# A change to a kernel

A Trainium2 kernel in Tile for eight cores. Each change is traced through the code before it is run; then its result is given, and at the end why.

## The inputs

From the reference program:

~~~python
kernel_name = 'mk_perceiver_d1_seqx_r8_101271'
~~~

The reference program's inputs, by name, type and shape, before any split over the cores:

~~~text
x: bfloat16 [2, 128, 256]
ctx_2048: bfloat16 [2, 2048, 256]
L0_xattn_Wq: bfloat16 [256, 256]
L0_xattn_Wk: bfloat16 [256, 256]
L0_xattn_Wv: bfloat16 [256, 256]
L0_attn_W_qkv: bfloat16 [256, 768]
L0_attn_b_qkv: bfloat16 [768]
L0_attn_W_out: bfloat16 [256, 256]
L0_attn_b_out: bfloat16 [256]
L0_ffn_gate_w: bfloat16 [64, 256]
L0_ffn_w_gate_up: bfloat16 [64, 352, 256]
L0_ffn_w_down: bfloat16 [64, 256, 176]
L0_ffn_ws_gate_up: bfloat16 [704, 256]
L0_ffn_ws_down: bfloat16 [256, 352]
~~~

## The kernel

This version passes the check below.

~~~python
import math
import concourse.bass as bass
from concourse import mybir
from concourse.bass import MemoryType
from concourse.masks import make_identity
from contextlib import ExitStack
BF = mybir.dt.bfloat16
F32 = mybir.dt.float32
ACT = mybir.ActivationFunctionType
ALU = mybir.AluOpType
AX = mybir.AxisListType
ET = mybir.EngineType
HG = ("core_b", "hbm")
ALL8 = ("core_a", "core_b", "hbm")
def input_shard_spec():
    return {
        "x": ("core_a", None, None),
        "ctx_2048": ("core_a", None, None),
        "L0_xattn_Wk": (HG, None),
        "L0_xattn_Wv": (HG, None),
        "L0_attn_W_qkv": (None, HG),
        "L0_attn_b_qkv": (HG,),
        "L0_ffn_w_gate_up": (ALL8, None, None),
        "L0_ffn_w_down": (ALL8, None, None),
        "L0_ffn_ws_down": (None, ALL8),
    }
def bc(ap, axis, n):
    ap = ap.unsqueeze(axis)
    shape = list(ap.shape)
    shape[axis] = n
    return ap.to_broadcast(shape)
def kernel(tc, ins, outs):
    with ExitStack() as es:
        _kernel(tc, ins, outs, es)
def _kernel(tc, ins, outs, es):
    nc = tc.nc
    full = lambda h: h[tuple(slice(None) for _ in h.shape)]
    ins = {n: full(h) for n, h in ins.items()}
    out = full(outs[0])
    x_d, ctx_d = ins["x"], ins["ctx_2048"]
    groups = [list(range(8))]
    cst = es.enter_context(tc.tile_pool(name="cst", bufs=1))
    wrk = es.enter_context(tc.tile_pool(name="wrk", bufs=2))
    region = tc.manual_schedule(engines={ET.PE, ET.Activation, ET.DVE, ET.SP, ET.Pool})
    region.__enter__()
    xs = cst.tile([128, 256], BF, name="xs")
    wkv = cst.tile([128, 256], BF, name="wkv")
    wq = cst.tile([128, 2, 256], BF, name="wq")
    ctx = cst.tile([128, 16, 256], BF, name="ctx")
    starts, chunks = [0, 2, 4, 8, 12], [2, 2, 4, 4, 4]
    def load_ctx(c):
        s, n = starts[c], chunks[c]
        nc.sync.dma_start(
            out=ctx[:, s : s + n, :],
            in_=ctx_d[0, s * 128 : (s + n) * 128, :].rearrange("(p n) d -> p n d", n=n),
        )
    nc.scalar.dma_start(out=wq[:], in_=ins["L0_xattn_Wq"].rearrange("(o p) d -> p o d", p=128))
    nc.scalar.preload_act_table_set("natural_log_exp_and_others")
    nc.sync.dma_start(out=xs[:], in_=x_d[0])
    nc.sync.dma_start(out=wkv[0:64, :], in_=ins["L0_xattn_Wk"])
    nc.sync.dma_start(out=wkv[64:128, :], in_=ins["L0_xattn_Wv"])
    for c in range(5):
        load_ctx(c)
    ps = es.enter_context(tc.tile_pool(name="ps", bufs=1, space=MemoryType.PSUM))
    cnt = [0, 0, 0]
    def bk(b, shape, dt=F32):
        cnt[0] += 1
        return ps.tile(shape, dt, name=f"b{b}_{cnt[0]}", offset=2048 * b, bufs=1)
    def ps_s():
        cnt[1] += 1
        return bk(2 * ((cnt[1] + 1) % 2), [128, 2, 512])
    def ps_tr(shape, dt=BF):
        cnt[2] += 1
        return bk(4 + cnt[2] % 2, shape, dt)
    def ps_pj(shape):
        return bk(6, shape)
    ones = cst.tile([128, 128], BF, name="ones")
    nc.vector.memset(ones[:], 1.0)
    eps5 = cst.tile([128, 1], F32, name="eps5")
    nc.vector.memset(eps5[:], 1e-5)
    eps6 = cst.tile([128, 1], F32, name="eps6")
    nc.vector.memset(eps6[:], 1e-6)
    pid = nc.vector.partition_id()
    grp = pid % 4
    bat = pid // 4
    idf = cst.tile([128, 128], F32, name="idf")
    make_identity(nc, idf[:])
    idb = cst.tile([128, 128], BF, name="idb")
    nc.vector.tensor_copy(idb[:], idf[:])
    acc = bk(7, [128, 2, 128])
    def warm(n):
        for _ in range(n):
            nc.tensor.matmul(
                acc[:, 0, :], lhsT=ones[:], rhs=ones[:], start=True, stop=True, skip_group_check=True
            )
    warm(22)
    wgu_d = ins["L0_ffn_w_gate_up"]
    gu = cst.tile([128, 2, 11, 256], BF, name="gu")
    wd = cst.tile([128, 2, 8, 176], BF, name="wd")
    wqkv = cst.tile([128, 2, 192], BF, name="wqkv")
    wout = cst.tile([64, 4, 256], BF, name="wout")
    bout = cst.tile([128, 256], BF, name="bout")
    brow = cst.tile([1, 192], BF, name="brow")
    gw = cst.tile([64, 256], BF, name="gw")
    sgu = cst.tile([44, 2, 256], BF, name="sgu")
    sd = cst.tile([128, 2, 44], BF, name="sd")
    nc.sync.dma_start(out=wqkv[:], in_=ins["L0_attn_W_qkv"].rearrange("(k p) n -> p k n", p=128))
    nc.sync.dma_start(out=brow[:], in_=ins["L0_attn_b_qkv"].unsqueeze(0))
    for s in range(2):
        nc.sync.dma_start(
            out=gu[:, s], in_=wgu_d[:, s * 176 : (s + 1) * 176, :].rearrange("e (j i) d -> e j i d", i=11)
        )
    nc.sync.dma_start(out=wout[:], in_=ins["L0_attn_W_out"].rearrange("(g p) n -> p g n", p=64))
    nc.sync.dma_start(out=bout[:], in_=ins["L0_attn_b_out"].partition_broadcast(128))
    nc.sync.dma_start(out=gw[:], in_=ins["L0_ffn_gate_w"])
    for hh in range(2):
        nc.sync.dma_start(
            out=wd[:, hh], in_=ins["L0_ffn_w_down"][:, hh * 128 : (hh + 1) * 128, :].rearrange("e p f -> p e f")
        )
    wsg = ins["L0_ffn_ws_gate_up"].rearrange("(s f) d -> f s d", s=2)
    nc.sync.dma_start(out=sgu[:], in_=wsg[bass.ds(nc.sync.partition_id() * 44, 44), :, :])
    nc.sync.dma_start(out=sd[:], in_=ins["L0_ffn_ws_down"].rearrange("(k p) f -> p k f", p=128))
    vaug = cst.tile([128, 16, 8, 32], BF, name="vaug")
    for v in range(4):
        nc.gpsimd.memset(vaug[:, 4 * v : 4 * v + 4], 0.0)
        nc.gpsimd.memset(vaug[:, 4 * v : 4 * v + 4, :, 8:9], 1.0)
    vs = cst.tile([128, 4, 17], BF, name="vs")
    mpad = cst.tile([128, 4, 32], BF, name="mpad")
    wqk = cst.tile([128, 2, 2, 4, 32], BF, name="wqk")
    bpad = cst.tile([1, 2, 4, 32], BF, name="bpad")
    qmask = cst.tile([128, 4], F32, name="qmask")
    nc.vector.tensor_reduce(
        qmask[:], idf[:].rearrange("p (c h d) -> p h c d", c=4, h=4), axis=AX.XY, op=ALU.add
    )
    st1 = wrk.tile([128, 6], F32, name="st1")
    mv1 = wrk.tile([128, 2], F32, name="mv1")
    nc.vector.bn_stats(st1[:], xs[:])
    nc.vector.bn_aggr(mv1[:], st1[:])
    xc = wrk.tile([128, 256], BF, name="xc")
    nc.vector.tensor_scalar(xc[:], xs[:], mv1[:, 0:1], None, op0=ALU.subtract)
    epsq = wrk.tile([128, 1], F32, name="epsq")
    nc.vector.tensor_scalar(epsq[:], mv1[:, 1:2], 1e-5, 1e-6, op0=ALU.add, op1=ALU.mult)
    def cp(eng, o, i):
        nc.vector.tensor_copy(o, i) if eng == "v" else nc.scalar.copy(o, i)
    kT = cst.tile([128, 8, 128], BF, name="kT")
    U = [dict() for _ in range(5)]
    def stepA(u, eng="v"):
        s, n = starts[u], chunks[u]
        ptr = ps_tr([128, n, 2, 128])
        for t in range(n):
            for k in range(2):
                nc.tensor.transpose(ptr[:, t, k, :], ctx[:, s + t, k * 128 : (k + 1) * 128], idb[:])
        cT = wrk.tile([128, 4, 2, 128], BF, name="cT")
        nc.vector.tensor_copy(cT[:, 0:n], ptr[:])
        U[u]["cT"] = cT
    def stepB(u, pk):
        n, cT = chunks[u], U[u]["cT"]
        for t in range(n):
            for k in range(2):
                nc.tensor.matmul(pk[:, t, :], lhsT=cT[:, t, k, :], rhs=wkvT[:, k, :], start=(k == 0), stop=(k == 1))
        U[u]["pk"] = pk
    def kview(t, n, s):
        return t.rearrange("p n (h d s) -> p (n h) d s", h=8, s=2)[:, :, :, s]
    def stepB2(u):
        n = chunks[u]
        kv = wrk.tile([128, 4, 128], BF, name="kv")
        nc.vector.tensor_copy(kv[:, 0:n], U[u]["pk"][:, 0:n])
        U[u]["kv"] = kv
    def stepC(u):
        s, n = starts[u], chunks[u]
        kv = U[u]["kv"][:, 0:n]
        ksq = wrk.tile([128, 32, 8], F32, name="ksq")
        nc.gpsimd.tensor_tensor(ksq[:, 0 : 8 * n], kview(kv, n, 0), kview(kv, n, 0), op=ALU.mult)
        nc.gpsimd.tensor_copy(vaug[:, s : s + n, :, 0:8].rearrange("p n h d -> p (n h) d"), kview(kv, n, 1))
        U[u]["ksq"] = ksq
    def stepD(u):
        n = chunks[u]
        ssk = wrk.tile([128, 32], F32, name="ssk", bufs=5)
        nc.vector.tensor_reduce(ssk[:, 0 : 8 * n], U[u]["ksq"][:, 0 : 8 * n], axis=AX.X, op=ALU.add)
        U[u]["ssk"] = ssk
    def stepE(u):
        m = 8 * chunks[u]
        lnk = wrk.tile([128, 32], F32, name="lnk")
        nc.scalar.activation(lnk[:, 0:m], U[u]["ssk"][:, 0:m], ACT.Ln, bias=eps6[:], scale=0.125)
        rk = wrk.tile([128, 32], F32, name="rk", bufs=5)
        nc.scalar.activation(rk[:, 0:m], lnk[:, 0:m], ACT.Exp, scale=-0.5)
        U[u]["rk"] = rk
    def stepF(u, src):
        m = 8 * chunks[u]
        kh = wrk.tile([128, 32, 8], BF, name="kh", bufs=5)
        nc.vector.tensor_tensor(kh[:, 0:m], src, bc(U[u]["rk"][:, 0:m], 2, 8), op=ALU.mult)
        U[u]["kh"] = kh
    def stepG(u):
        s, n = starts[u], chunks[u]
        pkt = ps_tr([128, n // 2, 128])
        khf = U[u]["kh"][:].rearrange("p a d -> p (a d)")
        for t in range(n // 2):
            nc.tensor.transpose(pkt[:, t, :], khf[:, t * 128 : (t + 1) * 128], idb[:])
        nc.vector.tensor_copy(kT[:, s // 2 : (s + n) // 2, :], pkt[:])
    def lnk(u):
        m = 8 * chunks[u]
        U[u]["lnk"] = wrk.tile([128, 32], F32, name="lnk")
        nc.scalar.activation(U[u]["lnk"][:, 0:m], U[u]["ssk"][:, 0:m], ACT.Ln, bias=eps6[:], scale=0.125)
    def rk(u):
        m = 8 * chunks[u]
        U[u]["rk"] = wrk.tile([128, 32], F32, name="rk", bufs=5)
        nc.scalar.activation(U[u]["rk"][:, 0:m], U[u]["lnk"][:, 0:m], ACT.Exp, scale=-0.5)
    wqT = cst.tile([128, 2, 2, 32], BF, name="wqT")
    pwq = [bk(0, [128, 2, 128], BF), bk(3, [128, 2, 128], BF)]
    for k in range(2):
        for o in range(2):
            nc.tensor.transpose(pwq[k][:, o, :], wq[:, o, k * 128 : (k + 1) * 128], idb[:])
    pxc = bk(1, [128, 2, 128], BF)
    for k in range(2):
        nc.tensor.transpose(pxc[:, k, :], xc[:, k * 128 : (k + 1) * 128], idb[:])
    p = bk(4, [128, 2, 128], BF)
    for k in range(2):
        nc.tensor.transpose(p[:, k, :], wkv[:, k * 128 : (k + 1) * 128], idb[:])
    for k in range(2):
        nc.vector.tensor_copy(wqT[:, k], pwq[k][:, :, bass.ds(grp * 32, 32)])
    xcT = cst.tile([128, 2, 128], BF, name="xcT")
    nc.vector.tensor_copy(xcT[:], pxc[:])
    wkvT = cst.tile([128, 2, 128], BF, name="wkvT")
    nc.scalar.copy(wkvT[:], p[:])
    warm(3)
    pq = bk(1, [128, 64])
    for k in range(2):
        nc.tensor.matmul(
            pq[:], lhsT=xcT[:, k, :], rhs=wqT[:, k].rearrange("p o c -> p (o c)"), start=(k == 0), stop=(k == 1)
        )
    sq = wrk.tile([128, 64], F32, name="sq")
    nc.scalar.activation(sq[:], pq[:], ACT.Square)
    ssq = wrk.tile([128, 8], F32, name="ssq")
    nc.vector.tensor_reduce(ssq[:], sq[:].rearrange("p (h d) -> p h d", d=8), axis=AX.X, op=ALU.add)
    stepA(0)
    lnq = wrk.tile([128, 8], F32, name="lnq")
    nc.scalar.activation(lnq[:], ssq[:], ACT.Ln, bias=epsq[:], scale=0.125)
    rq = wrk.tile([128, 8], F32, name="rq")
    nc.scalar.activation(rq[:], lnq[:], ACT.Exp, scale=-0.5)
    stepA(1)
    warm(3)
    pk0 = bk(2, [128, 2, 128])
    stepB(0, pk0)
    qh = wrk.tile([128, 2, 8, 8], BF, name="qh")
    for c in range(2):
        nc.vector.tensor_tensor(qh[:, c], pq[:].rearrange("p (h d) -> p h d", d=8), bc(rq[:], 2, 8), op=ALU.mult)
    pk1 = bk(6, [128, 2, 128])
    for u, pk in ((0, pk0), (1, pk1)):
        if u:
            stepB(1, pk1)
        ksq_ = wrk.tile([128, 32, 8], F32, name="ksq")
        nc.scalar.activation(ksq_[:, 0:16], kview(pk[:], 2, 0), ACT.Square)
        U[u]["ksq"] = ksq_
        stepD(u)
    pqT = [bk(0, [128, 128], BF), bk(3, [128, 128], BF)]
    for c in range(2):
        nc.tensor.transpose(pqT[c][:], qh[:].rearrange("p c h d -> p (c h d)"), idb[:])
    lnk(0)
    rk(0)
    lnk(1)
    qbd = cst.tile([128, 4, 128], BF, name="qbd")
    qbdf = qbd[:].rearrange("p h q -> p (h q)")
    def mask(h):
        if h % 2 == 0:
            nc.vector.tensor_scalar(qbd[:, h, :], pqT[0][:], qmask[:, h : h + 1], None, op0=ALU.mult)
        else:
            nc.scalar.mul(qbd[:, h, :], pqT[1][:], qmask[:, h : h + 1])
    mask(0)
    mask(1)
    rk(1)
    mask(2)
    mask(3)
    stepF(0, kview(pk0[:], 2, 0))
    nc.scalar.copy(vaug[:, 0:2, :, 0:8].rearrange("p n h d -> p (n h) d"), kview(pk0[:], 2, 1))
    ptr2 = ps_tr([128, 4, 2, 128])
    for i in range(4):
        for k in range(2):
            nc.tensor.transpose(ptr2[:, i, k, :], ctx[:, 4 + i, k * 128 : (k + 1) * 128], idb[:])
    warm(8)
    U[2]["cT"] = wrk.tile([128, 4, 2, 128], BF, name="cT")
    nc.vector.tensor_copy(U[2]["cT"][:, 0:2], ptr2[:, 0:2])
    stepF(1, kview(pk1[:], 2, 0))
    nc.scalar.copy(vaug[:, 2:4, :, 0:8].rearrange("p n h d -> p (n h) d"), kview(pk1[:], 2, 1))
    pkt0 = bk(1, [128, 128], BF)
    nc.tensor.transpose(pkt0[:], U[0]["kh"][:].rearrange("p a d -> p (a d)")[:, 0:128], idb[:])
    nc.vector.tensor_copy(kT[:, 0, :], pkt0[:])
    nc.vector.tensor_copy(U[2]["cT"][:, 2:4], ptr2[:, 2:4])
    sps, pts = {}, {}
    def S(t):
        sp = ps_s()
        for j in range(2):
            r = 64 * (t % 2) + 32 * j
            nc.tensor.matmul(
                sp[:, j, :], lhsT=kT[r : r + 32, t // 2, :], rhs=qbdf[r : r + 32, :], start=True, stop=True,
                tile_position=(r, 0),
            )
        sps[t] = sp
    def E(t):
        pt = wrk.tile([128, 2, 4, 128], BF, name="p", bufs=4)
        nc.scalar.activation(pt[:].rearrange("p j h q -> p j (h q)"), sps[t][:], ACT.Exp, scale=float(8 ** -0.5))
        pts[t] = pt
    def PV(t):
        for j in range(2):
            for h in range(4):
                nc.tensor.matmul(
                    acc[32 * h : 32 * h + 32, j, :], lhsT=vaug[:, t, 4 * j + h, :], rhs=pts[t][:, j, h, :],
                    start=(t == 0 and j == 0), stop=(t == 15), tile_position=(0, 32 * h), skip_group_check=True,
                )
    guT = cst.tile([128, 2, 2, 11, 128], BF, name="guT")
    wdT = cst.tile([128, 12, 256], BF, name="wdT")
    sguT = cst.tile([128, 2, 2, 128], BF, name="sguT")
    nc.gpsimd.memset(sguT[:], 0.0)
    nc.gpsimd.memset(wdT[:, 11, :], 0.0)
    gwT = cst.tile([128, 2, 64], BF, name="gwT")
    wdf = wd[:].rearrange("p h e f -> p h (e f)")
    def trG(s, i0, n, eng):
        p = ps_tr([128, 2, 4, 128])
        for k in range(2):
            for i in range(n):
                nc.tensor.transpose(p[:, k, i, :], gu[:, s, i0 + i, k * 128 : (k + 1) * 128], idb[:])
        cp(eng, guT[:, s, :, i0 : i0 + n, :], p[:, :, 0:n, :])
    held = []
    def trD(i0, n, eng):
        p = ps_tr([128, n, 2, 128])
        for i in range(n):
            for k in range(2):
                nc.tensor.transpose(p[:, i, k, :], wdf[:, k, i0 + i :: 11], idb[:])
        held.append((wdT[:, i0 : i0 + n, :].rearrange("p i (k h) -> p i k h", k=2), p))
        if eng:
            trD_evac(eng)
    def trD_evac(eng):
        o, p = held.pop()
        cp(eng, o, p[:])
    def trS(p):
        psg = p[:, 0:176].rearrange("p (s k f) -> p s k f", s=2, k=2)
        for s in range(2):
            for k in range(2):
                nc.tensor.transpose(psg[:, s, k, :], sgu[:, s, k * 128 : (k + 1) * 128], idb[0:44, 0:44])
        psd = p[0:44, 256:512].rearrange("p (k h) -> p k h", k=2)
        for k in range(2):
            nc.tensor.transpose(psd[:, k, :], sd[:, k, :], idb[:])
        pgw = p[:, 512:640].rearrange("p (k e) -> p k e", k=2)
        for k in range(2):
            nc.tensor.transpose(pgw[:, k, :], gw[:, k * 128 : (k + 1) * 128], idb[0:64, 0:64])
        nc.scalar.copy(sguT[:, :, :, 0:44], psg)
        nc.scalar.copy(wdT[0:44, 11, :].rearrange("p (k h) -> p k h", k=2), psd)
        nc.scalar.copy(gwT[:], pgw)
    def prep(u, step):
        if step == "A":
            stepA(u)
        elif step == "B":
            pk = ps_pj([128, chunks[u], 128])
            stepB(u, pk)
        elif step == "B2":
            stepB2(u)
            stepC(u)
        elif step == "D":
            stepD(u)
        elif step == "E":
            stepE(u)
        elif step == "F":
            stepF(u, kview(U[u]["kv"][:, 0 : chunks[u]], chunks[u], 0))
        elif step == "G":
            stepG(u)
    x1 = cst.tile([128, 8, 64], BF, name="x1")
    def stepAh(u, h, part="pv"):
        s = starts[u] + 2 * h
        if "p" in part:
            ptr = U[u][f"ptr{h}"] = ps_tr([128, 2, 2, 128])
            for t in range(2):
                for k in range(2):
                    nc.tensor.transpose(ptr[:, t, k, :], ctx[:, s + t, k * 128 : (k + 1) * 128], idb[:])
        if "v" in part:
            if h == 0:
                U[u]["cT"] = wrk.tile([128, 4, 2, 128], BF, name="cT")
            nc.vector.tensor_copy(U[u]["cT"][:, 2 * h : 2 * h + 2], U[u][f"ptr{h}"][:])
    def stepBh(u, h):
        if h == 0:
            U[u]["pk"] = bk(6, [128, 4, 128])
        pk, cT = U[u]["pk"], U[u]["cT"]
        for t in (2 * h, 2 * h + 1):
            for k in range(2):
                nc.tensor.matmul(pk[:, t, :], lhsT=cT[:, t, k, :], rhs=wkvT[:, k, :], start=(k == 0), stop=(k == 1))
    def stepV(u, eng):
        s, n = starts[u], chunks[u]
        eng.tensor_copy(
            vaug[:, s : s + n, :, 0:8].rearrange("p n h d -> p (n h) d"), kview(U[u]["kv"][:, 0:n], n, 1)
        )
    def stepC2(u):
        n = chunks[u]
        ksq = wrk.tile([128, 32, 8], F32, name="ksq")
        k_ = kview(U[u]["kv"][:, 0:n], n, 0)
        nc.vector.tensor_tensor(ksq[:, 0 : 8 * n], k_, k_, op=ALU.mult)
        U[u]["ksq"] = ksq
        stepV(u, nc.gpsimd)
    gq = []
    for s_ in range(2):
        for i in range(11):
            gq.append((s_, i))
    def trW(n, eng="v"):
        blks = [gq.pop(0) for _ in range(n)]
        p = ps_tr([128, n, 2, 128])
        for a, (s, i) in enumerate(blks):
            for k in range(2):
                nc.tensor.transpose(p[:, a, k, :], gu[:, s, i, k * 128 : (k + 1) * 128], idb[:])
        if all(b[0] == blks[0][0] for b in blks):
            s, i = blks[0]
            cp(eng, guT[:, s, :, i : i + n, :].rearrange("p k i c -> p i k c"), p[:])
        else:
            for a, (s, i) in enumerate(blks):
                cp(eng, guT[:, s, :, i, :], p[:, a])
    stepG(1)
    S(0)
    U[2]["pk"] = bk(6, [128, 4, 128])
    stepB(2, U[2]["pk"])
    S(1)
    warm(4)
    region.__exit__(None, None, None)
    es.enter_context(tc.manual_schedule(engines={ET.PE, ET.Activation, ET.DVE, ET.SP}))
    def sq2():
        ksq = wrk.tile([128, 32, 8], F32, name="ksq")
        U[2]["kk"] = kk = wrk.tile([128, 32, 8], BF, name="kk")
        nc.vector.tensor_copy(kk[:], kview(U[2]["pk"][:], 4, 0))
        nc.vector.tensor_tensor(ksq[:], kk[:], kk[:], op=ALU.mult)
        U[2]["ksq"] = ksq
        stepD(2)
        nc.vector.tensor_copy(
            vaug[:, 4:8, :, 0:8].rearrange("p n h d -> p (n h) d"), kview(U[2]["pk"][:], 4, 1)
        )
    def slotF(u):
        stepF(u, kview(U[u]["kv"][:], 4, 0))
    def kvsq(u):
        stepB2(u)
        stepC2(u)
        stepD(u)
    pre = {
        2: lambda: stepG(2),
        6: lambda: stepG(3),
        10: lambda: stepG(4),
    }
    post = {
        0: lambda: (sq2(), stepAh(3, 0)),
        1: lambda: (stepE(2), stepF(2, U[2]["kk"][:]), stepAh(3, 1), trW(2)),
        2: lambda: stepBh(3, 0),
        3: lambda: (stepBh(3, 1), kvsq(3), trW(2)),
        5: lambda: (stepAh(4, 0), stepAh(4, 1), stepE(3), slotF(3)),
        7: lambda: (stepBh(4, 0), stepBh(4, 1), kvsq(4)),
        9: lambda: (stepE(4), slotF(4), trW(2), trW(2)),
        11: lambda: (trW(2), trW(2)),
        13: lambda: (trW(2), trW(2), consts()),
        14: lambda: trW(2),
    }
    dr = es.enter_context(tc.tile_pool(name="dr", bufs=1, space=MemoryType.DRAM))
    def norm_check():
        z = wrk.tile([128, 136], F32, name="z")
        c = 0
        for s_, r_, m in [(U[u]["ssk"], U[u]["rk"], 8 * chunks[u]) for u in range(5)] + [(ssq, rq, 8)]:
            nc.gpsimd.tensor_tensor(z[:, c : c + m], s_[:, 0:m], r_[:, 0:m], op=ALU.mult)
            nc.gpsimd.tensor_tensor(z[:, c : c + m], z[:, c : c + m], r_[:, 0:m], op=ALU.mult)
            c += m
        nc.gpsimd.tensor_scalar(z[:], z[:], 16.0, None, op0=ALU.is_gt)
        nc.gpsimd.tensor_tensor(z[:, 0:8], z[:, 0:8], z[:, 128:136], op=ALU.add)
        for m in (64, 32, 16, 8, 4, 2, 1):
            nc.gpsimd.tensor_tensor(z[:, 0:m], z[:, 0:m], z[:, m : 2 * m], op=ALU.add)
        zm = wrk.tile([1, 1], F32, name="zm")
        nc.gpsimd.tensor_reduce(zm[:], z[:, 0:1], axis=AX.C, op=ALU.add)
        bad = wrk.tile([1, 1], mybir.dt.int32, name="bad")
        nc.gpsimd.tensor_scalar(bad[:], zm[:, 0:1], 0.0, None, op0=ALU.is_gt)
        return nc.values_load(bad[:], engines=[ET.Pool], min_val=0, max_val=1)
    xown = cst.tile([128, 2, 32], BF, name="xown")
    selx = cst.tile([128, 16], BF, name="selx")
    def consts():
        nc.vector.tensor_copy(selx[:], idb[:, bass.ds(pid * 16, 16)])
        nc.vector.tensor_copy(xown[:], xs[:].rearrange("p (j c) -> p j c", j=2)[:, :, bass.ds(grp * 32, 32)])
        with nc.allow_low_precision(reason="0/1 mask"):
            nc.vector.tensor_reduce(selr[:], idf[:].rearrange("p (r a) -> p a r", r=8), axis=AX.X, op=ALU.add)
    selr = cst.tile([128, 16], BF, name="selr")
    for t in range(16):
        E(t)
        if t in pre:
            pre[t]()
        if t + 2 < 16:
            S(t + 2)
        if t == 15:
            trW(2)
            PV(15)
        elif t % 2 == 0:
            if t:
                PV(t - 1)
            PV(t)
        if t in post:
            post[t]()
        if t == 10:
            cc1_ctx = tc.collective(replica_groups=groups, shared_outs=[x1[:]], sems=1)
            cc1 = cc1_ctx.__enter__()
            unsafe = norm_check()
            nc.gpsimd.memset(vs[:], 1.0)
            nc.gpsimd.memset(mpad[:], 0.0)
            nc.gpsimd.memset(bpad[:], 0.0)
            w4 = wqkv[:].rearrange("p k (h c) -> p k h c", c=48)
            for s in range(2):
                for k in range(2):
                    nc.gpsimd.tensor_copy(wqk[:, s, k], w4[:, k, :, 16 * s : 16 * s + 32])
            for s in range(2):
                nc.gpsimd.tensor_copy(
                    bpad[:, s, :, 0:16], brow[:].rearrange("p (h c) -> p h c", c=48)[:, :, 16 * s : 16 * s + 16]
                )
    def max_attention():
        g = nc.gpsimd
        qd = dr.tile([64, 128], BF, name="qd")
        md = dr.tile([8, 16, 128], F32, name="md")
        me = dr.tile([8, 128], F32, name="me")
        nd = dr.tile([8, 9, 128], F32, name="nd")
        for o in range(2):
            for h in range(4):
                r = 32 * o + 8 * h
                g.dma_start(out=qd[r : r + 8, :], in_=qbd[r : r + 8, h, :])
        qB = cst.tile([128, 64, 128], BF, name="qB")
        g.dma_start(out=qB[:].rearrange("p c q -> p (c q)"), in_=qd[:].flatten().partition_broadcast(128))
        kall = cst.tile([128, 16, 8, 8], BF, name="kall")
        for u in range(5):
            s, n = starts[u], chunks[u]
            g.tensor_copy(kall[:, s : s + n], U[u]["kh"][:, 0 : 8 * n].rearrange("p (t h) d -> p t h d", h=8))
        base = cst.tile([128, 1], F32, name="base")
        g.memset(base[:], math.exp(8 ** -0.5))
        pr = cst.tile([128, 5, 16, 128], F32, name="pr")
        m16 = cst.tile([16, 16, 128], F32, name="m16")
        m1 = cst.tile([1, 128], F32, name="m1")
        mb = cst.tile([128, 128], F32, name="mb")
        n1 = cst.tile([1, 9, 128], F32, name="n1")
        sc = pr[:, 4]
        for h in range(8):
            for e in range(2):
                g.tensor_tensor(
                    pr[:, 0:4], bc(kall[:, :, h, 4 * e : 4 * e + 4].rearrange("p t d -> p d t"), 3, 128),
                    bc(qB[:, 8 * h + 4 * e : 8 * h + 4 * e + 4, :], 2, 16), op=ALU.mult,
                )
                g.tensor_tensor(pr[:, 0:2], pr[:, 0:2], pr[:, 2:4], op=ALU.add)
                if e:
                    g.tensor_tensor(sc, sc, pr[:, 0], op=ALU.add)
                    g.tensor_tensor(sc, sc, pr[:, 1], op=ALU.add)
                else:
                    g.tensor_tensor(sc, pr[:, 0], pr[:, 1], op=ALU.add)
            g.tensor_reduce(m16[0:1], sc, axis=AX.C, op=ALU.max)
            g.dma_start(out=md[h : h + 1], in_=m16[0:1])
            g.dma_start(out=m16[:, 0, :], in_=md[h])
            g.tensor_reduce(m1[:], m16[:, 0, :], axis=AX.C, op=ALU.max)
            g.dma_start(out=me[h : h + 1, :], in_=m1[:])
            g.dma_start(out=mb[:], in_=me[h, :].partition_broadcast(128))
            g.tensor_tensor(sc, sc, bc(mb[:], 1, 16), op=ALU.subtract)
            scf = sc.rearrange("p t q -> p (t q)")
            g.tensor_tensor(scf, base[:].to_broadcast([128, 2048]), scf, op=ALU.pow)
            for e in range(2):
                g.tensor_tensor(
                    pr[:, 0:4], bc(vaug[:, :, h, 4 * e : 4 * e + 4].rearrange("p t d -> p d t"), 3, 128),
                    bc(sc, 1, 4), op=ALU.mult,
                )
                w = 4 + e
                for n in (8, 4, 2, 1):
                    g.tensor_tensor(pr[:, 0:w, 0:n], pr[:, 0:w, 0:n], pr[:, 0:w, n : 2 * n], op=ALU.add)
                g.tensor_reduce(n1[:, 4 * e : 4 * e + w], pr[:, 0:w, 0], axis=AX.C, op=ALU.add)
            g.dma_start(out=nd[h : h + 1], in_=n1[:])
        num = cst.tile([128, 8, 9], F32, name="num")
        g.dma_start(out=num[:], in_=nd[:].rearrange("h d q -> q h d"))
        neg = cst.tile([128, 1], F32, name="neg")
        g.memset(neg[:], -1.0)
        g.tensor_tensor(num[:, :, 8], num[:, :, 8], neg[:].to_broadcast([128, 8]), op=ALU.pow)
        g.tensor_tensor(num[:, :, 0:8], num[:, :, 0:8], bc(num[:, :, 8], 2, 8), op=ALU.mult)
        g.tensor_tensor(
            mine[:].rearrange("p j (h d) -> p j h d", d=8), num[:, :, 0:8].rearrange("p (j h) d -> p j h d", j=2),
            xown[:].rearrange("p j (h d) -> p j h d", d=8), op=ALU.add,
        )
    accs = wrk.tile([128, 2, 128], F32, name="accs")
    po = bk(6, [128, 2, 4, 32])
    def warmb(b, n):
        t = bk(b, [128, 128])
        for _ in range(n):
            nc.tensor.matmul(t[:], lhsT=ones[:], rhs=ones[:], start=True, stop=True)
    warmb(0, 6)
    for j in range(2):
        nc.scalar.copy(accs[:, j, :], acc[:, j, :])
        nc.tensor.transpose(po[:, j].rearrange("p h d -> p (h d)"), accs[:, j, :], idf[:])
    rden = wrk.tile([128, 2, 4], F32, name="rden")
    nc.vector.reciprocal(rden[:], po[:, :, :, 8])
    o1 = wrk.tile([128, 2, 4, 8], F32, name="o1")
    nc.vector.tensor_tensor(
        o1[:].rearrange("p j h d -> p (j h) d"), po[:, :, :, 0:8].rearrange("p j h d -> p (j h) d"),
        bc(rden[:].rearrange("p j h -> p (j h)"), 2, 8), op=ALU.mult,
    )
    mine = wrk.tile([128, 2, 32], BF, name="mine")
    nc.vector.tensor_tensor(
        mine[:], o1[:].rearrange("p j h d -> p j (h d)"),
        xown[:], op=ALU.add,
    )
    with tc.If(unsafe != 0):
        max_attention()
    (recv,) = cc1.sems
    inc = cc1.remote_dma_broadcast_einops(
        x1[:], mine[:].rearrange("p j c -> p (j c)"), remote_sem=recv, repeat="R p f -> S p R f"
    )
    cc1.wait_inc(recv, inc, acquire=[x1[:]])
    cc1_ctx.__exit__(None, None, None)
    pb = bk(7, [128, 2])
    for s in range(2):
        nc.tensor.matmul(
            pb[:, s : s + 1], lhsT=bpad[:, s].rearrange("p h c -> p (h c)"), rhs=ones[0:1, 0:1], start=True, stop=True
        )
    trW(len(gq), "v")
    trD(0, 2, "s")
    trD(2, 2, "v")
    trD(4, 2, "s")
    bqkv = cst.tile([128, 2], F32, name="bqkv")
    nc.scalar.copy(bqkv[:], pb[:])
    warmb(7, 12)
    at = cst.tile([64, 8, 128], BF, name="at")
    cc2_ctx = tc.collective(replica_groups=groups, shared_outs=[at[:]], sems=1)
    cc2 = cc2_ctx.__enter__()
    def rstd_of(var, name):
        ln = wrk.tile([128, 1], F32, name="ln_" + name)
        nc.scalar.activation(ln[:], var, ACT.Ln, bias=eps5[:])
        r = wrk.tile([128, 1], F32, name="r_" + name)
        nc.scalar.activation(r[:], ln[:], ACT.Exp, scale=-0.5)
        return r
    x1o = x1[:, bass.ds(bat * 4, 4), :]
    st2 = wrk.tile([128, 6], F32, name="st2")
    nc.vector.bn_stats(st2[:], x1o)
    mv2 = wrk.tile([128, 2], F32, name="mv2")
    nc.vector.bn_aggr(mv2[:], st2[:])
    r2 = rstd_of(mv2[:, 1:2], "2")
    xn = wrk.tile([128, 2, 4, 32], BF, name="xn")
    nc.vector.tensor_scalar(
        xn[:].rearrange("p j g c -> p g j c"), x1o.rearrange("p g (j c) -> p g j c", j=2),
        mv2[:, 0:1], r2[:], op0=ALU.subtract, op1=ALU.mult,
    )
    trD(6, 2, "s")
    xnf = xn[:].rearrange("p j g c -> p (j g c)")
    p = bk(6, [128, 2, 128], BF)
    for k in range(2):
        nc.tensor.transpose(p[:, k, :], xnf[:, k * 128 : (k + 1) * 128], idb[:])
    xnT = wrk.tile([128, 2, 128], BF, name="xnT")
    nc.vector.tensor_copy(xnT[:], p[:])
    warmb(7, 5)
    pqs = bk(4, [128, 128])
    pks = bk(5, [128, 128])
    pvs = bk(6, [128, 64])
    w4 = wqkv[:].rearrange("p k (h c) -> p k h c", c=48)
    b4 = brow[:].rearrange("p (h c) -> p h c", c=48)
    nc.tensor.matmul(pvs[:], lhsT=ones[0:1, :], rhs=b4[:, :, 32:48], start=True, stop=False)
    for k in range(2):
        nc.tensor.matmul(pqs[:], lhsT=wqk[:, 0, k].rearrange("p h c -> p (h c)"), rhs=xnT[:, k, :], start=(k == 0), stop=(k == 1))
    for k in range(2):
        nc.tensor.matmul(pks[:], lhsT=wqk[:, 1, k].rearrange("p h c -> p (h c)"), rhs=xnT[:, k, :], start=(k == 0), stop=(k == 1))
    for k in range(2):
        nc.tensor.matmul(pvs[:], lhsT=xnT[:, k, :], rhs=w4[:, k, :, 32:48], start=False, stop=(k == 1))
    qsT = wrk.tile([128, 128], BF, name="qsT")
    nc.vector.tensor_scalar(qsT[:], pqs[:], bqkv[:, 0:1], None, op0=ALU.add)
    ksT = wrk.tile([128, 128], BF, name="ksT")
    nc.scalar.activation(ksT[:], pks[:], ACT.Identity, bias=bqkv[:, 1:2])
    nc.scalar.copy(vs[:, :, 0:16], pvs[:].rearrange("p (h d) -> p h d", d=16))
    warmb(7, 6)
    sq_, ss = [], []
    for hp in range(2):
        s = bk(2 * hp, [128, 2, 512])
        sq_.append(s)
        for u in range(2):
            r = 32 * (2 * hp + u)
            nc.tensor.matmul(s[:, u, 0:128], lhsT=qsT[r : r + 16, :], rhs=ksT[r : r + 16, :], start=True, stop=True, tile_position=(r, 0))
    for hp in range(2):
        nc.vector.tensor_reduce(mpad[:, 2 * hp : 2 * hp + 2, 0:1], sq_[hp][:, :, 0:128], axis=AX.X, op=ALU.max, negate=True)
    for hp in range(2):
        s = bk(4 + 2 * hp, [128, 2, 512])
        ss.append(s)
        for u in range(2):
            r = 32 * (2 * hp + u)
            nc.tensor.matmul(s[:, u, 0:128], lhsT=ksT[r : r + 16, :], rhs=qsT[r : r + 16, :], start=True, stop=False, tile_position=(r, 0))
    warmb(1, 6)
    pm = bk(0, [128, 128], BF)
    nc.tensor.transpose(pm[:], mpad[:].rearrange("p h c -> p (h c)"), idb[:])
    mT = wrk.tile([128, 128], BF, name="mT")
    nc.vector.tensor_copy(mT[:], pm[:])
    px = [bk(2, [128, 256]), bk(3, [128, 256])]
    def px_init(b):
        nc.tensor.matmul(
            px[b][:], lhsT=idb[:], rhs=x1[:, 4 * b : 4 * b + 4, :].rearrange("p g (j c) -> p j g c", j=2),
            start=True, stop=False,
        )
        nc.tensor.matmul(px[b][:], lhsT=idb[:], rhs=bout[:], start=False, stop=False)
    px_init(0)
    warmb(1, 2)
    pt = wrk.tile([128, 4, 128], BF, name="pt")
    for hp in range(2):
        for u in range(2):
            r = 32 * (2 * hp + u)
            nc.tensor.matmul(ss[hp][:, u, 0:128], lhsT=ones[r : r + 1, :], rhs=mT[r : r + 1, :], start=False, stop=True, tile_position=(r, 0))
        nc.scalar.activation(pt[:, 2 * hp : 2 * hp + 2, :], ss[hp][:, :, 0:128], ACT.Exp, scale=0.25)
    px_init(1)
    warmb(1, 2)
    pa = bk(0, [128, 4, 17])
    for h in range(4):
        nc.tensor.matmul(pa[:, h, :], lhsT=pt[:, h, :], rhs=vs[:, h, :], start=True, stop=True)
    rs = wrk.tile([128, 4], F32, name="rs")
    nc.vector.reciprocal(rs[:], pa[:, :, 16])
    ao = wrk.tile([128, 4, 16], BF, name="ao")
    nc.vector.tensor_tensor(ao[:], pa[:, :, 0:16], bc(rs[:], 2, 16), op=ALU.mult)
    warmb(1, 4)
    pao = bk(6, [64, 128], BF)
    nc.tensor.transpose(pao[:], ao[:].rearrange("p h d -> p (h d)"), idb[:])
    mine2 = wrk.tile([64, 128], BF, name="mine2")
    nc.vector.tensor_copy(mine2[:], pao[:])
    (recv,) = cc2.sems
    inc = cc2.remote_dma_broadcast_einops(at[:], mine2[:], remote_sem=recv, repeat="R p f -> S p R f")
    cc2.wait_inc(recv, inc, acquire=[at[:]])
    cc2_ctx.__exit__(None, None, None)
    trD(8, 3, "v")
    trS(bk(7, [128, 1024], BF))
    warmb(1, 14)
    rv = cst.tile([128, 512], BF, name="rv")
    cc3_ctx = tc.collective(replica_groups=groups, shared_outs=[rv[:]], sems=1)
    cc3 = cc3_ctx.__enter__()
    for b in range(2):
        for g in range(4):
            nc.tensor.matmul(px[b][:], lhsT=at[:, 4 * b + g, :], rhs=wout[:, g, :], start=False, stop=(g == 3))
    xT = cst.tile([128, 2, 256], BF, name="xT")
    mv3 = cst.tile([128, 2, 2], F32, name="mv3")
    xn3 = cst.tile([128, 2, 256], BF, name="xn3")
    r3 = []
    for b in range(2):
        st3 = wrk.tile([128, 6], F32, name="st3")
        nc.vector.bn_stats(st3[:], px[b][:])
        nc.vector.bn_aggr(mv3[:, b, :], st3[:])
        r3.append(rstd_of(mv3[:, b, 1:2], "3"))
    nc.scalar.preload_act_table_set("silu_and_others")
    for b in range(2):
        nc.vector.tensor_scalar(
            xn3[:, b, :], px[b][:], mv3[:, b, 0:1], r3[b][:], op0=ALU.subtract, op1=ALU.mult
        )
    x2 = cst.tile([128, 2, 256], F32, name="x2")
    for b in range(2):
        nc.scalar.copy(x2[:, b, :], px[b][:])
    pl = [bk(0, [128, 64]), bk(1, [128, 64])]
    warmb(1, 18)
    for b in range(2):
        pxt = bk(6 + b, [128, 2, 128], BF)
        for k in range(2):
            nc.tensor.transpose(pxt[:, k, :], xn3[:, b, k * 128 : (k + 1) * 128], idb[:])
        nc.vector.tensor_copy(xT[:, :, b * 128 : (b + 1) * 128], pxt[:])
        if b == 0:
            warmb(1, 3)
    def PL(b):
        for k in range(2):
            nc.tensor.matmul(
                pl[b][:], lhsT=xT[:, k, b * 128 : (b + 1) * 128], rhs=gwT[:, k, :], start=(k == 0), stop=(k == 1)
            )
    top = wrk.tile([128, 2, 8], F32, name="top")
    ntop = wrk.tile([128, 2], F32, name="ntop")
    th = wrk.tile([128, 2, 64], F32, name="th")
    ex = wrk.tile([128, 2, 64], F32, name="ex")
    s64 = wrk.tile([128, 2], F32, name="s64")
    s6 = wrk.tile([128, 2], F32, name="s6")
    w = wrk.tile([128, 2, 64], F32, name="w")
    hall = cst.tile([128, 12, 256], BF, name="hall")
    gus, sgs = {}, {}
    pairs = [[11, 0], [1, 2], [3, 4], [5, 6], [7, 8], [9, 10]]
    def GU(n, bs=slice(0, 256), gs=(0, 1)):
        if n not in gus:
            gus[n] = bk([4, 6, 2][n % 3], [128, 2, 2, 256])
        for g in gs:
            for a, i in enumerate(pairs[n]):
                for k in range(2):
                    lhsT = guT[:, g, k, i, :] if i < 11 else sguT[:, g, k, :]
                    nc.tensor.matmul(gus[n][:, g, a, bs], lhsT=lhsT, rhs=xT[:, k, bs], start=(k == 0), stop=(k == 1))
    def SI(n):
        sgs[n] = wrk.tile([128, 2, 256], BF, name="sg", bufs=3)
        nc.scalar.activation(sgs[n][:], gus[n][:, 0], ACT.Silu)
    us = {}
    def CU(n):
        us[n] = wrk.tile([128, 2, 256], BF, name="u", bufs=3)
        nc.scalar.copy(us[n][:], gus[n][:, 1])
    def HU(n):
        i = pairs[n][0]
        if n:
            nc.vector.tensor_tensor(hall[:, i : i + 2, :], sgs[n][:], us[n][:], op=ALU.mult)
        else:
            for a, i in enumerate(pairs[0]):
                nc.vector.tensor_tensor(hall[:, i, :], sgs[0][:, a], us[0][:, a], op=ALU.mult)
    def HC(n):
        i, q = (pairs[n][0], 2) if n else (0, 1)
        nc.vector.tensor_tensor(hall[:, i : i + q, :], hall[:, i : i + q, :], bc(comb[:], 1, q), op=ALU.mult)
    PL(0)
    GU(0, slice(0, 128), (0,))
    PL(1)
    GU(0, slice(0, 128), (1,))
    GU(0, slice(128, 256))
    for b in range(2):
        nc.vector.max(top[:, b, :], pl[b][:])
    nc.vector.tensor_scalar(ntop[:], top[:, :, 0], -0.5, None, op0=ALU.mult)
    for b in range(2):
        nc.scalar.activation(th[:, b, :], pl[b][:], ACT.Tanh, bias=ntop[:, b : b + 1], scale=0.5)
    ys_ = []
    def DN(n):
        for i, b in [(i, b) for i in pairs[n] for b in range(2)] if n < 5 else [(i, b) for b in range(2) for i in pairs[n]]:
                nc.tensor.matmul(
                    ys_[b][:], lhsT=hall[:, i, b * 128 : (b + 1) * 128], rhs=wdT[:, i, :],
                    start=(i == 11), stop=(i == 10),
                )
    nth = wrk.tile([128, 2, 64], F32, name="nth")
    nc.vector.tensor_scalar(nth[:], th[:], -1.0, 1.0, op0=ALU.mult, op1=ALU.add)
    nc.vector.reciprocal(nth[:], nth[:])
    for b in range(2):
        nc.vector.scalar_tensor_tensor(
            ex[:, b, :], th[:, b, :], 1.0, nth[:, b, :], op0=ALU.add, op1=ALU.mult, accum_out=s64[:, b : b + 1]
        )
    for b in range(2):
        nc.vector.scalar_tensor_tensor(
            w[:, b, :], pl[b][:], top[:, b, 5:6], ex[:, b, :], op0=ALU.is_ge, op1=ALU.mult, accum_out=s6[:, b : b + 1]
        )
    den = wrk.tile([128, 2], F32, name="den")
    nc.vector.scalar_tensor_tensor(den[:], s64[:], 1e-20, s6[:], op0=ALU.mult, op1=ALU.add)
    rd = wrk.tile([128, 2], F32, name="rd")
    nc.vector.reciprocal(rd[:], den[:])
    cmb = wrk.tile([128, 2, 8, 16], BF, name="cmb")
    for b in range(2):
        nc.vector.tensor_scalar(
            cmb[:, b], bc(w[:, b, bass.ds(pid * 8, 8)], 2, 16), rd[:, b : b + 1], None, op0=ALU.mult
        )
    comb = cst.tile([128, 256], BF, name="comb")
    for n in range(4):
        if n:
            GU(n)
        SI(n)
        CU(n)
    pc = bk(1, [128, 2, 128], BF)
    for b in range(2):
        nc.tensor.transpose(pc[:, b, :], cmb[:, b].rearrange("p e j -> p (e j)"), idb[:])
    HU(0)
    nc.vector.tensor_copy(comb[:], pc[:].rearrange("p b t -> p (b t)"))
    HC(0)
    for n in range(4, 6):
        GU(n)
        SI(n)
        CU(n)
    for n in range(1, 6):
        HU(n)
        HC(n)
    ys_ += [bk(0, [128, 256]), bk(1, [128, 256])]
    for n in range(6):
        DN(n)
    ys = wrk.tile([128, 2, 256], BF, name="ys")
    nc.vector.tensor_copy(ys[:, 0], ys_[0][:])
    nc.scalar.copy(ys[:, 1], ys_[1][:])
    (recv,) = cc3.sems
    inc = cc3.remote_dma_broadcast_einops(
        rv[:], ys[:].rearrange("p b h -> p (b h)"), remote_sem=recv, rearrange="R (S a) c -> S (R a) c", sizes={"a": 16}
    )
    x2s = cst.tile([128, 2, 2, 256], BF, name="x2s")
    nc.gpsimd.tensor_copy(x2s[:, 0], x2[:])
    nc.gpsimd.tensor_tensor(x2s[:, 1], x2[:], x2s[:, 0], op=ALU.subtract)
    cc3.wait_inc(recv, inc, acquire=[rv[:]])
    cc3_ctx.__exit__(None, None, None)
    fin = cst.tile([128, 512], BF, name="fin")
    cc4_ctx = tc.collective(replica_groups=groups, shared_outs=[fin[:]], sems=1)
    cc4 = cc4_ctx.__enter__()
    pr = [bk(4, [16, 256]), bk(5, [16, 256])]
    for b in range(2):
        for v in range(2):
            nc.tensor.matmul(pr[b][:], lhsT=selx[:], rhs=x2s[:, v, b, :], start=(v == 0), stop=False)
    warmb(2, 8)
    rsum = wrk.tile([16, 512], BF, name="rsum")
    for b in range(2):
        nc.tensor.matmul(pr[b][:], lhsT=selr[:], rhs=rv[:, 256 * b : 256 * b + 256], start=False, stop=True)
        cp("vs"[b], rsum[:, 256 * b : 256 * b + 256], pr[b][:])
    (recv,) = cc4.sems
    inc = cc4.remote_dma_broadcast_einops(fin[:], rsum[:], remote_sem=recv, repeat="R a c -> S (R a) c")
    cc4.wait_inc(recv, inc, acquire=[fin[:]])
    cc4_ctx.__exit__(None, None, None)
    nc.sync.dma_start(out=out.rearrange("b p h -> p b h"), in_=fin[:].rearrange("p (b h) -> p b h", b=2))
~~~

## The check

Each version is built for the chip and then run in the instruction-level simulator with its race detector on. The run must end, and the outputs must be finite and agree with the reference within bounds. A version can fail by a data race, a semaphore race, a deadlock, NaN or inf, wrong values, a read of memory that it has not written, or a refusal by the build. The simulator fills memory that was never written with NaN and refuses most reads of bytes that still belong to an earlier tile. Tile gives a tile its slot at its first write; tiles of one tag take their slots in the order in which the code first writes them, while other ready work may be reordered; a deadlock over slots is found when the kernel is built.

## Change 1, to the kernel above

~~~diff
--- before.py
+++ after.py
@@ -414,7 +414,8 @@
     U[2]["pk"] = bk(6, [128, 4, 128])
     stepB(2, U[2]["pk"])
     S(1)
-    warm(4)
+    stepAh(3, 0, "p")
+    stepAh(3, 1, "p")
     region.__exit__(None, None, None)
     es.enter_context(tc.manual_schedule(engines={ET.PE, ET.Activation, ET.DVE, ET.SP}))
     def sq2():
@@ -424,6 +425,8 @@
         nc.vector.tensor_tensor(ksq[:], kk[:], kk[:], op=ALU.mult)
         U[2]["ksq"] = ksq
         stepD(2)
+        stepAh(3, 0, "v")
+        stepAh(3, 1, "v")
         nc.vector.tensor_copy(
             vaug[:, 4:8, :, 0:8].rearrange("p n h d -> p (n h) d"), kview(U[2]["pk"][:], 4, 1)
         )
@@ -433,16 +436,31 @@
         stepB2(u)
         stepC2(u)
         stepD(u)
+    held_w = []
+    def trWp(n):
+        blks = [gq.pop(0) for _ in range(n)]
+        p = ps_tr([128, n, 2, 128])
+        for a, (s, i) in enumerate(blks):
+            for k in range(2):
+                nc.tensor.transpose(p[:, a, k, :], gu[:, s, i, k * 128 : (k + 1) * 128], idb[:])
+        held_w.append((blks, p))
+    def trWe(eng="v"):
+        blks, p = held_w.pop(0)
+        for a, (s, i) in enumerate(blks):
+            if all(b[0] == blks[0][0] for b in blks):
+                n = len(blks)
+                cp(eng, guT[:, s, :, i : i + n, :].rearrange("p k i c -> p i k c"), p[:])
+                break
+            cp(eng, guT[:, s, :, i, :], p[:, a])
     pre = {
-        2: lambda: stepG(2),
+        2: lambda: (stepG(2), trWe(), trWe()),
         6: lambda: stepG(3),
         10: lambda: stepG(4),
     }
     post = {
-        0: lambda: (sq2(), stepAh(3, 0)),
-        1: lambda: (stepE(2), stepF(2, U[2]["kk"][:]), stepAh(3, 1), trW(2)),
-        2: lambda: stepBh(3, 0),
-        3: lambda: (stepBh(3, 1), kvsq(3), trW(2)),
+        0: lambda: sq2(),
+        1: lambda: (stepE(2), stepF(2, U[2]["kk"][:]), trWp(2), trWp(2)),
+        3: lambda: (stepBh(3, 0), stepBh(3, 1), kvsq(3)),
         5: lambda: (stepAh(4, 0), stepAh(4, 1), stepE(3), slotF(3)),
         7: lambda: (stepBh(4, 0), stepBh(4, 1), kvsq(4)),
         9: lambda: (stepE(4), slotF(4), trW(2), trW(2)),
~~~

### Trace

1. The diff, hunk by hunk.
   - Hunk 1: `warm(4)` (PE, bank 7) is replaced by `stepAh(3, 0, "p")` and `stepAh(3, 1, "p")`. These are two `ps_tr([128, 2, 2, 128])` tiles, filled by PE transposes of `ctx` tiles 8 to 11.
   - Hunk 2: `sq2` gains the two `"v"` halves, which are DVE copies into `U[3]["cT"]` (tag `cT`, bufs 2).
   - Hunk 3a: `trWp` takes blocks from `gq` and transposes them into a `ps_tr` tile. `trWe` copies the oldest held tile to `guT`.
   - Hunk 3b: `pre[2]` becomes `stepG(2), trWe(), trWe()`. `post[0]` is `sq2()` alone. `post[1]` ends in `trWp(2), trWp(2)` in place of `stepAh(3, 1), trW(2)`. `post[2]` goes. `post[3]` holds both `stepBh(3, ·)` and `kvsq(3)`, without its `trW(2)`.

2. Bank numbering for `ps_tr`. The helper does `cnt[2] += 1` and returns `bk(4 + cnt[2] % 2, ...)`, so odd calls take bank 5 and even calls bank 4. By hand:
   - call 1, `stepA(0)`: bank 5
   - call 2, `stepA(1)`: bank 4
   - call 3, `ptr2`: bank 5
   - call 4, `stepG(1)`: bank 4
   - call 5, `stepAh(3, 0, "p")`: bank 5
   - call 6, `stepAh(3, 1, "p")`: bank 4
   - call 7, first `trWp(2)`: bank 5
   - call 8, second `trWp(2)`: bank 4
   - call 9, `stepG(2)`: bank 5

   Each tile starts at `offset=2048 * b`, so any two tiles of one bank overlap from byte 0.

3. Hunk 1, calls 5 and 6. Do earlier readers of banks 5 and 4 come before them? Bank 5 held `ptr2`, read by the two DVE copies into `U[2]["cT"]`, both written before `stepG(1)`. Bank 4 held the `stepG(1)` tile, read by its own `nc.vector.tensor_copy(kT[:, s // 2 ...], pkt[:])`. Both reads precede the new writes in code and wait on nothing later, so PE waits only for finished-in-order DVE work. The source `ctx` tiles 8 to 11 come from `load_ctx(3)`, which is issued at the top. The removed `warm(4)` wrote only scratch in `acc`, which `PV(0)` restarts with `start=(t == 0 and j == 0)`. No fault lies here.

4. Hunk 2, the `cT` slots. The order of first writes is `stepA(0)`, `stepA(1)`, `U[2]`, `U[3]`. With bufs 2, `U[3]` reuses the slot of `stepA(1)`, whose last reader is `stepB(1, pk1)` on PE, far earlier. `stepAh(3, 0, "v")` creates the tile because `h == 0`, and fills entries 0:2; the second call fills 2:4. `U[3]["ptr0"]` and `["ptr1"]` were set in hunk 1 before `sq2` runs at t = 0. The copies are DVE reads of PSUM bf16 into SBUF, which the Trainium skill's PSUM page allows at any dtype.

5. Removal of `post[2]` and the new `post[3]`. Bank 6 for `U[3]["pk"]` now starts at t = 3. Its former tile, `U[2]["pk"]`, is read by `kk` and the `vaug` copy in `sq2` at t = 0, so the bank is free. `kvsq(3)` follows both halves on DVE and reads all four `pk` entries. `slotF(3)` at t = 5 still follows it. This closes.

6. `trWp` and `trWe` indices. `gq` gives (0,0),(0,1) to the first call and (0,2),(0,3) to the second. In `trWe` both blocks share s = 0, so the first pass copies `guT[:, 0, :, i : i + 2, :]` and breaks. Shapes match `p` of `[128, 2, 2, 128]`. `held_w.pop(0)` returns the older tile first. The number of blocks consumed by t = 3 is four, as before, so the later calls still cover all 22.

7. Order of release in banks 5 and 4 around t = 1 and t = 2. The loop at t = 1 does `E(1)`, `S(3)`, then `post[1]`: PE fills call 7 (bank 5) and call 8 (bank 4). Before those, calls 5 and 6 were read by DVE in `sq2` at t = 0, so these two fills can proceed. At t = 2 the loop does `E(2)`, then `pre[2]`. The question is what `stepG(2)` needs before it can write.
   - It does `pkt = ps_tr([128, n // 2, 128])`, call 9, bank 5, and PE transposes into it.
   - Bank 5 is still owned by call 7's tile, whose only reader is the first `trWe()`, written after `stepG(2)` in the same lambda.
   - The tile occupies 1024 bytes per partition from the bank's start; `pkt` with n = 4 is 2 × 128 × 2 = 512 bytes from the same start. They overlap.

8. Whether any engine can break that. The second region is `tc.manual_schedule(engines={ET.PE, ET.Activation, ET.DVE, ET.SP})`, so PE and DVE run as written. DVE's sequence at that point is `tensor_copy(kT[:, 2:4, :], pkt[:])`, then `trWe` for call 7, then `trWe` for call 8. Both `trWe()` calls use the default `eng="v"`, so `cp` takes `nc.vector.tensor_copy`.
   - PE's first transpose of `pkt` waits for release of call 7's tile, that is, for the first `trWe` copy.
   - That copy stands behind the `kT` copy on DVE.
   - The `kT` copy waits for PE's transposes of `pkt`.

   In this `manual_schedule` region DVE keeps the written order, so the later copy cannot overtake. The three form a cycle on every schedule.

9. Could the parity have come out otherwise? With call 9 on bank 4 it would meet call 8's tile, also unread until the second `trWe`. Both banks are held, so either parity gives the same cycle. In the earlier version each `trW` evacuated its tile in the same call, so `stepG(2)` found no unread tile ahead of it.

10. Weighing. Steps 3 to 6 found nothing. Steps 7 to 9 give a slot cycle among PE, the `kT` copy and the first `trWe`, certain and independent of timing, met when the build places the tiles. A stale read or a race would require the overwrite to be let through, which the tile release does not do. The forecast is a deadlock, found at build time.

Verdict before the run: it deadlocks (chance of passing: 4 in 100).

### Result

The version deadlocked.

~~~text
concourse.bass_interp.DeadlockException: Deadlock detected!
Tile b5_25_409 (needed by I-410, InstMatmult from kernel.py::198) is waiting for a slot of tag 'offset=10240 bytes=2048 bufs=1 align_bytes=32' of pool 'ps' (bufs=1); all of that tag's slots are held by b5_23_397.
If the tiles on a line above must be live at the same time, raise bufs= for their tag or give some of them another tag.
If tiles on the same bytes must be live at the same time, give one of them other bytes, for example with offset= or a larger ring window.
Core 0, ins I-411, InstMatmult from kernel.py::198 deadlocked waiting for instruction I-410, InstMatmult from kernel.py::198 to start in instruction I-411
Core 0, ins I-412, InstTensorCopy from kernel.py::199 deadlocked waiting for instruction I-411, InstMatmult from kernel.py::198 to complete in instruction I-412
Core 0, ins I-412, InstTensorCopy from kernel.py::199 deadlocked waiting for instruction I-410, InstMatmult from kernel.py::198 to complete in instruction I-412
Core 0, ins I-413, InstTensorCopy from kernel.py::144 deadlocked waiting for instruction I-412, InstTensorCopy from kernel.py::199 to start in instruction I-413
Core 0, ins I-414, InstTensorCopy from kernel.py::144 deadlocked waiting for instruction I-413, InstTensorCopy from kernel.py::144 to start in instruction I-414
Core 0, ins I-416, InstMatmult from kernel.py::293 deadlocked waiting for instruction I-412, InstTensorCopy from kernel.py::199 to complete in instruction I-416
Core 0, ins I-416, InstMatmult from kernel.py::293 deadlocked waiting for instruction I-411, InstMatmult from kernel.py::198 to start in instruction I-416
Core 0, ins I-417, InstMatmult from kernel.py::293 deadlocked waiting for instruction I-412, InstTensorCopy from kernel.py::199 to complete in instruction I-417
Core 0, ins I-417, InstMatmult from kernel.py::293 deadlocked waiting for instruction I-416, InstMatmult from kernel.py::293 to start in instruction I-417
[cut]
~~~

## Trying a fix

Steps 7 and 8 found it. `b5_25_409` is the `pkt` of `stepG(2)`, offset 10240 is bank 5, and `b5_23_397` is the first `trWp` tile. I-412 is the `kT` copy, and I-413 and I-414 are the `trWe` copies behind it. One `trWe()` must precede `stepG(2)`.

~~~diff
--- before.py
+++ after.py
@@ -454,5 +454,5 @@
             cp(eng, guT[:, s, :, i, :], p[:, a])
     pre = {
-        2: lambda: (stepG(2), trWe(), trWe()),
+        2: lambda: (trWe(), stepG(2), trWe()),
         6: lambda: stepG(3),
         10: lambda: stepG(4),
~~~

The first `trWe` copy now waits only for finished PE transposes, so bank 5 is free before `pkt`. Bank 4 is evacuated at t = 2, before its next `ps_tr` tile in `stepAh(4, 0)` at t = 5. `S(4)` still follows the `kT` copy. The counts of `ps_tr` calls and `gq` blocks stay the same. The remaining risk is a second fault hidden by the deadlock; the walk through banks 4, 5 and 6 shows none. Chance of passing: 93 in 100.

The patched version passed the check.

The run confirms that moving one `trWe()` ahead of `stepG(2)` cures the fault for the check; the patched version was not run on a chip. The whole change stays, but the `kT` copy now stands behind one `guT` copy. "One `trWe()` must precede `stepG(2)`" is stricter than the rule. While `pkt` takes the bank of the first `trWp` tile, the copy of that tile must not wait behind the `kT` copy; by the code, making that copy on ACT would also break the cycle, which was not run.

## Why change 1 failed

The rule that decides the case is in the message and the code: an offset tag with bufs=1 is one slot, and a new tile gets it only after the old tile's last use, read or write (here the first `trWe` copy). In the `manual_schedule` region neither PE nor DVE can reorder its way out.

On a chip. The build stops while the instructions are being ordered, so no program exists and nothing reaches a chip.

The trace in hindsight. The forecast was right. Steps 7 and 8 decided it, and the message confirms the bank, both tiles and the order of the DVE copies. Step 9's remark that bank 4 would jam too was not run, but follows from the code. The counts of nine `ps_tr` calls, 1024 against 512 bytes, and four blocks by t = 3 all recount. No second fault showed. The patched version keeps the `stepAh(3, ...)` moves cleared in steps 3 to 5 and both `trWp(2)` calls; its pass supports them together in the simulator.

To carry over. When a change splits a PSUM fill from its evacuation, number the rotating-bank calls through the evacuation, and check whether a tile requested in between, in a fixed-order region, needs a bank that still has a reader queued behind that tile's own reader.
